# A change to a kernel

A Trainium2 kernel in raw Bass. Each change is traced through the code before it is run; then its result is given, and at the end why.

## The inputs

The reference program's inputs, by name, type and shape:

~~~text
x: float32 [16, 512, 256]
ctx_1024: float32 [16, 64, 256]
L0_ffn_w_gate: float32 [704, 256]
L0_ffn_w_up: float32 [704, 256]
L0_ffn_w_down: float32 [256, 704]
~~~

## The kernel

This version passes the check below. Parts that the changes do not touch are left out, as marked.

~~~python
from contextlib import ExitStack
import concourse.bass as bass
from concourse import mybir
ALU = mybir.AluOpType
ACT = mybir.ActivationFunctionType
F32 = mybir.dt.float32
F16 = mybir.dt.float16
BF16 = mybir.dt.bfloat16
I32 = mybir.dt.int32
AX_X = mybir.AxisListType.X
RMAX = bass.bass_isa.ReduceOp.max
P = 128
BLOCK = 16
LN_EPS = 1e-5
SCALE_FLOOR = 1e-12
SIXTH = 1.0 / 6.0
ROUNDER = float(2 ** 22)
ROUNDER_FLOOR = 1.5 * ROUNDER
TIES_DOWN = 1.0 - 2.0 ** -22
EXPONENT_BITS = 0x7F800000
class Place:
    def __init__(self, slot, turn, slots_per_turn, tiles_per_group):
        self.slot, self.turn = slot, turn
        self.per_tile, self.per_group = slots_per_turn, slots_per_turn // tiles_per_group
    def index(self, g):
        return g if self.turn is None else self.turn * self.per_group + g
    def tiles(self, n, each=1, plus=0):
        return self.sum(each * self.per_tile, each * n + plus)
    def groups(self, n, each=1, plus=0):
        return self.sum(each * self.per_group, each * n + plus)
    def sum(self, per_turn, fixed):
        if self.turn is None:
            return fixed
        assert fixed > 0, "a wait's count stays positive"
        return self.turn * per_turn + fixed
def wait(engine, semaphore, count):
    if not isinstance(count, int) or count > 0:
        engine.wait_ge(semaphore, count)
def xattn_fp4_ffn_kernel(nc, x, ctx_in, w_gate, w_up, w_down, out):
    B, S, D = x.shape
    V = ctx_in.shape[1]
    F = w_gate.shape[0]
    TPG = S // P
    TILES = B * TPG
    KC = D // P
    ZB = D // BLOCK
    HB = F // BLOCK
    FC = -(-F // P)
    FP = FC * P
    BANK = 512
    RING = 3
    SLOTS = RING * TPG
    assert TPG == 4 and D == 256 and V == 64 and F % BLOCK == 0 and 2 * F <= 3 * BANK
    FIRST = -11
    LOOP_FROM, TURNS = 5, (TILES - 11 - 5) // SLOTS
    LOOP_TO = LOOP_FROM + SLOTS * TURNS
    LAST = TILES + 1
    with ExitStack() as stack:
        def sb(name, shape, dtype=F32):
            return stack.enter_context(nc.sbuf_tensor(name, shape, dtype))
        def psum(name, words):
            return stack.enter_context(nc.psum_tensor(name, [P, words], F32))
        def sem(name):
            return stack.enter_context(nc.semaphore(name))
        gu_ps = psum("gu_ps", 3 * BANK)
        hT_ps = psum("hT_ps", 2 * BANK)
        down_ps = psum("down_ps", BANK)
# ... lines 68 to 72 left out
        WB = max(w_blocks)
        WF = WB * BLOCK
# ... lines 75 to 193 left out
        x1_ready = sem("x1_ready")
# ... lines 195 to 206 left out
        zT_saved = sem("zT_saved")
# ... lines 208 to 236 left out
        def is_tile(at, n):
            return at.turn is not None or 0 <= n < TILES
        def is_group(at, g):
            return at.turn is not None or 0 <= g < B
        def run(engine, slot_body):
            for s in range(FIRST, LOOP_FROM):
                slot_body(Place(s, None, SLOTS, TPG))
            with engine.Fori(0, TURNS) as turn:
                for s in range(LOOP_FROM, LOOP_FROM + SLOTS):
                    slot_body(Place(s, turn, SLOTS, TPG))
            for s in range(LOOP_TO, LAST + 1):
                slot_body(Place(s, None, SLOTS, TPG))
# ... lines 249 to 260 left out
        def _(sp):
            def load(at, g):
                if g >= RING:
                    wait(sp, x1_ready, at.groups(g - RING + 1))
                b = at.index(g)
                sp.dma_start(x_in[g % RING][:], x[b].rearrange("(p t) d -> p t d", t=TPG)).then_inc(x_loaded[g % RING], 16)
                sp.dma_start(ctx_rows[g % RING][:], ctx_in[b]).then_inc(ctx_loaded[g % RING], 16)
            def store(at, g):
                wait(sp, rows_ready, at.groups(g, TPG, TPG))
                sp.dma_start(out[at.index(g)].rearrange("(p t) d -> p t d", t=TPG),
                             x1[g % RING][:]).then_inc(rows_stored[g % RING], 16)
            flat = Place(0, None, SLOTS, TPG)
            full = F // P * P
            load(flat, 0)
            for n, w in enumerate((w_gate, w_up)):
                sp.dma_start(w_raw[n][:, 0:(FC - 1) * D].rearrange("p (c d) -> p c d", d=D),
                             w[0:full].rearrange("(c p) d -> p c d", p=P)).then_inc(w_loaded[n], 16)
                sp.dma_start(w_raw[n][0:F - full, (FC - 1) * D:FC * D], w[full:F]).then_inc(w_loaded[n], 16)
            sp.dma_start(w_raw[2][:].rearrange("p (c f) -> p c f", f=F),
                         w_down.rearrange("(c p) f -> p c f", p=P)).then_inc(w_loaded[2], 16)
            for g in range(1, 5):
                load(flat, g)
            turns = (B - 5) // RING
            with sp.Fori(0, turns) as turn:
                for g in range(RING):
                    at = Place(0, turn, SLOTS, TPG)
                    store(at, g)
                    load(at, g + 5)
            for g in range(turns * RING, B):
                store(flat, g)
                if g + 5 < B:
                    load(flat, g + 5)
            for b in range(RING):
                sp.wait_ge(rows_stored[b], 16 * len(range(b, B, RING)))
        @block.gpsimd
        def _(pool):
# ... lines 297 to 303 left out
            pool.tensor_copy(ident16[:], ident[:]).then_inc(ident16_ready, 1)
            def norm_factors(at, which, g):
                wait(pool, ln_var_ready[which], at.groups(g, 1, 1))
                wait(pool, xhat_ready if which == 0 else z_ready, at.groups(g))
                pool.tensor_tensor(ln_vareps[:], ln_var[which][:], eps_tile[:],
                                   ALU.add).then_inc(ln_vareps_ready[which], 1)
                wait(pool, ln_vareps_ready[which], at.groups(g, 1, 1))
                pool.tensor_tensor(ln_rstd[which][:], ln_vareps[:], minus_half[:],
                                   ALU.pow).then_inc(ln_rstd_ready[which], 1)
                wait(pool, ln_rstd_ready[which], at.groups(g, 1, 1))
                pool.tensor_tensor(ln_mr[:], ln_sums[which][:, :, 1], ln_rstd[which][:],
                                   ALU.mult).then_inc(ln_mr_ready[which], 1)
                wait(pool, ln_mr_ready[which], at.groups(g, 1, 1))
                pool.tensor_tensor(ln_shift[which][:], ln_mr[:], minus_half[:],
                                   ALU.mult).then_inc(ln_shift_ready[which], 1)
# ... lines 319 to 327 left out
            pool.wait_ge(half_ready, 1)
            def z_over_scale(at, g):
                wait(pool, z_inv_ready, at.groups(g, 1, 1))
                wait(pool, z_sum_ready, at.groups(g, 2))
                pool.tensor_tensor(z_v[:].rearrange("p t (j b) -> p t j b", b=ZB),
                                   z[:].rearrange("p t (j b) -> p t j b", b=ZB),
                                   z_inv[:].unsqueeze(2).broadcast_to((P, TPG, BLOCK, ZB)),
                                   ALU.mult).then_inc(z_v_ready, 1)
# ... lines 336 to 347 left out
            def out_factor(at, n):
                wait(pool, h_exp_ready, at.tiles(n, 1, 1))
                wait(pool, ffn_ready, at.tiles(n - 1))
                pool.tensor_tensor(h_out[n % 2][:], h_exp[n % 2][:], w_exp[:, 2:3], ALU.mult).then_inc(h_out_ready, 1)
            def add_rows(at, n):
                g, t = n // TPG, n % TPG
                wait(pool, ffn_ready, at.tiles(n, 1, 1))
                pool.tensor_tensor(x1[g % RING][:, t, :], ffn[:], x1[g % RING][:, t, :], ALU.add).then_inc(rows_ready, 1)
            def slot(at):
                s = at.slot
                kind = s % TPG
                if s == -10:
                    pool.wait_ge(w_topped, 3)
                    pool.partition_all_reduce(w_alltop[:], w_top[:], P, RMAX).then_inc(w_alltopped, 1)
                if s in (-10, -9, -8):
                    weight_over_scale(s + 10)
                if kind == 2 and is_group(at, (s + 10) // 4):
                    norm_factors(at, 0, (s + 10) // 4)
                if is_tile(at, s):
                    h_over_scale(at, s)
                if is_tile(at, s + 1):
                    gate_times_up(at, s + 1)
                if is_tile(at, s - 2):
                    add_rows(at, s - 2)
                if is_tile(at, s):
                    out_factor(at, s)
                if kind == 0 and is_group(at, (s + 4) // 4):
                    norm_factors(at, 1, (s + 4) // 4)
                if kind == 1 and is_group(at, (s + 3) // 4):
                    z_over_scale(at, (s + 3) // 4)
            run(pool, slot)
        @block.scalar
        def _(act):
            def weight_magnitude(i):
                n = w_blocks[i] * BLOCK
                act.wait_ge(w_v_ready, i + 1)
                wait(act, w_grid_ready, i - 1)
                act.activation(w_mag[i % 2][:, 0:n], w_v[i % 2][:, 0:n], ACT.Abs, scale=ROUNDER).then_inc(w_mag_ready, 1)
            def save_weight(i):
                for u in range(4):
                    hl, c = u // 2, u % 2
                    f = 4 * i + u
                    act.wait_ge(wT_ready, f + 1)
                    src = weight_bank(f)
                    if i < 2:
                        act.activation(by_block(wgu[:, hl, c, i * F:(i + 1) * F], HB),
                                       src[:, 0:F].rearrange("p (b j) -> p j b", j=BLOCK),
                                       ACT.Copy).then_inc(wT_saved, 1)
                    else:
                        act.activation(wd[:, hl, :, c * P:(c + 1) * P],
                                       src[:, 0:FP].rearrange("p (c n) -> p c n", n=P),
                                       ACT.Copy).then_inc(wT_saved, 1)
            def normalise_x(at, g):
                wait(act, ln_shift_ready[0], at.groups(g, 1, 1))
                wait(act, xhatT_ready, at.groups(g, 2, 0))
                for t in range(TPG):
                    last = act.activation(xhat[:, t, :], x_in[g % RING][:, t, :], ACT.Identity,
                                          bias=ln_shift[0][:, t:t + 1], scale=ln_rstd[0][:, t:t + 1])
                last.then_inc(xhat_ready, 1)
            def save_xhatT(at, g, half):
                wait(act, xhatT_ready, at.groups(g, 2, half + 1))
                wait(act, scores_ready, at.groups(g))
                act.activation(xhatT[:, 2 * half:2 * half + 2],
                               att_ps[half][:].rearrange("p (t c n) -> p t c n", t=2, c=KC),
                               ACT.Copy).then_inc(xhatT_saved, 1)
            def save_ctxT(at, g):
                wait(act, ctxT_ready, at.groups(g, 1, 1))
                wait(act, scores_ready, at.groups(g))
                act.activation(ctxT[:], ctxT_view().rearrange("p (c v) -> p c v", c=KC),
                               ACT.Copy).then_inc(ctxT_saved, 1)
            def exps(at, g):
                wait(act, s_diff_ready, at.groups(g, 1, 1))
                wait(act, probsT_ready, at.groups(g))
                wait(act, p_sum_ready, at.groups(g))
                act.activation(probs[:], s_diff[:], ACT.Exp).then_inc(probs_ready, 1)
            def save_probsT(at, g):
                wait(act, probsT_ready, at.groups(g, 1, 1))
                wait(act, mixed_ready, at.groups(g, 2, 0))
                act.activation(probsT[:], att_ps[0][0:V, :].rearrange("v (t n) -> v t n", t=TPG),
                               ACT.Copy).then_inc(probsT_saved, 1)
            def normalise_x1(at, g):
                wait(act, ln_shift_ready[1], at.groups(g, 1, 1))
                wait(act, z_v_ready, at.groups(g))
                wait(act, z_max_ready, at.groups(g))
                for t in range(TPG):
                    last = act.activation(by_block(z[:, t, :], ZB),
                                          x1[g % RING][:, t, :].rearrange("p (b j) -> p j b", j=BLOCK),
                                          ACT.Identity, bias=ln_shift[1][:, t:t + 1],
                                          scale=ln_rstd[1][:, t:t + 1])
                last.then_inc(z_ready, 1)
            def z_magnitude(at, g):
                wait(act, z_v_ready, at.groups(g, 1, 1))
                wait(act, z_grid_ready, at.groups(g, 2))
                act.activation(z_mag[:].rearrange("p t d -> p (t d)"), z_v[:].rearrange("p t d -> p (t d)"), ACT.Abs,
                               scale=ROUNDER).then_inc(z_mag_ready, 1)
            def save_zT(at, g, half):
                wait(act, zT_ready, at.groups(g, 2, half + 1))
                wait(act, up_ready, at.tiles(TPG * (g - 1)))
                act.activation(zT[g % RING][:, 2 * half:2 * half + 2].rearrange("p t h c n -> p (t h c n)"),
                               att_ps[1][:].bitcast(F16), ACT.Copy).then_inc(zT_saved, 1)
            def silu_of_gate(at, n):
                wait(act, gate_ready, at.tiles(n, 1, 1))
                wait(act, h_ready, at.tiles(n))
                act.activation(silu[:], gu_ps[:, 0:F], ACT.Silu, scale=w_exp[:, 0:1]).then_inc(silu_ready, 1)
            def save_up(at, n):
                wait(act, up_ready, at.tiles(n, 1, 1))
                wait(act, h_ready, at.tiles(n))
                act.activation(up[:], gu_ps[:, F:2 * F], ACT.Copy, scale=w_exp[:, 1:2]).then_inc(up_saved, 1)
# ... lines 456 to 460 left out
            def h_magnitude(at, n):
                wait(act, h_v_ready, at.tiles(n, 1, 1))
                wait(act, h_grid_ready, at.tiles(n - 1))
                act.activation(h_mag[n % 2][:], h_v[n % 2][:], ACT.Abs, scale=ROUNDER).then_inc(h_mag_ready, 1)
            def scale_down(at, n):
                wait(act, down_ready, at.tiles(n, 1, 1))
                wait(act, h_out_ready, at.tiles(n, 1, 1))
                wait(act, rows_ready, at.tiles(n))
                act.activation(ffn[:], down_ps[:, 0:D], ACT.Copy, scale=h_out[n % 2][:]).then_inc(ffn_ready, 1)
            def slot(at):
                s = at.slot
                kind = s % TPG
                if s in (-10, -9, -8):
                    weight_magnitude(s + 10)
                if s in (-8, -7, -6):
                    save_weight(s + 8)
                for hl in (0, 1):
                    if is_tile(at, s - 2):
                        save_hT(at, s - 2, hl)
                if kind == 1 and is_group(at, (s + 7) // 4):
                    save_xhatT(at, (s + 7) // 4, 0)
                    save_xhatT(at, (s + 7) // 4, 1)
                if kind == 2 and is_group(at, (s + 2) // 4):
                    z_magnitude(at, (s + 2) // 4)
                if is_tile(at, s + 1):
                    silu_of_gate(at, s + 1)
                    save_up(at, s + 1)
                if kind == 1 and is_group(at, (s + 7) // 4):
                    save_ctxT(at, (s + 7) // 4)
                if kind == 3 and is_group(at, (s + 5) // 4):
                    save_probsT(at, (s + 5) // 4)
                if is_tile(at, s):
                    h_magnitude(at, s)
                if is_tile(at, s - 2):
                    scale_down(at, s - 2)
                if kind == 2 and is_group(at, (s + 2) // 4):
                    save_zT(at, (s + 2) // 4, 0)
                if kind == 2 and is_group(at, (s + 6) // 4):
                    exps(at, (s + 6) // 4)
                if kind == 3 and is_group(at, (s + 1) // 4):
                    save_zT(at, (s + 1) // 4, 1)
                if kind == 3 and is_group(at, (s + 9) // 4):
                    normalise_x(at, (s + 9) // 4)
                if kind == 0 and is_group(at, (s + 4) // 4):
                    normalise_x1(at, (s + 4) // 4)
            run(act, slot)
        @block.vector
        def _(dve):
            def weight_scales():
                for n in (0, 1):
                    dve.memset(w_raw[n][F % P:P, (FC - 1) * D:FC * D], 0.0).then_inc(pads_ready, 1)
                dve.memset(wq_hl[2][:, :, :, F:FP], 0.0).then_inc(pads_ready, 1)
                dve.memset(h_hl[:, :, F:FP], 0.0).then_inc(pads_ready, 1)
                for i in range(3):
                    nb = w_blocks[i]
                    dve.wait_ge(w_loaded[i], 32 if i < 2 else 16)
                    if i < 2:
                        dve.wait_ge(pads_ready, i + 1)
# ... lines 519 to 530 left out
                for i in range(3):
                    nb = w_blocks[i]
                    dve.wait_ge(w_recip, i + 1)
                    dve.tensor_scalar(w_inv[:, i, 0:nb], w_inv[:, i, 0:nb], TIES_DOWN, None,
                                      ALU.mult).then_inc(w_inverted, 1)
            def weight_pair_scales():
                dve.wait_ge(w_alltopped, 1)
                dve.tensor_scalar(w_exp[:].bitcast(I32), w_alltop[:].bitcast(I32), EXPONENT_BITS, None,
                                  ALU.bitwise_and).then_inc(w_exp_ready, 1)
                dve.wait_ge(w_exp_ready, 1)
                dve.reciprocal(w_expinv[:], w_exp[:]).then_inc(w_expinv_ready, 1)
                dve.wait_ge(w_expinv_ready, 1)
                for i in range(3):
                    nb = w_blocks[i]
                    dve.tensor_scalar(w_scale_hi[:, i, 0:nb], w_scale[:, i, 0:nb], w_expinv[:, i:i + 1], None,
                                      ALU.mult).then_inc(w_hi_scaled, 1)
                for i in range(3):
                    nb = w_blocks[i]
                    dve.wait_ge(w_hi_scaled, i + 1)
                    dve.scalar_tensor_tensor(w_scale_lo[:, i, 0:nb], w_scale[:, i, 0:nb], w_expinv[:, i:i + 1],
                                             w_scale_hi[:, i, 0:nb], ALU.mult, ALU.subtract).then_inc(w_lo_scaled, 1)
            def weight_pairs(i):
                n = w_blocks[i] * BLOCK
                chunks = FC if i < 2 else KC
                blocks = w_blocks[i] // chunks
                dve.wait_ge(w_mag_ready, i + 1)
                dve.wait_ge(w_v_ready, i + 1)
                dve.scalar_tensor_tensor(w_sum[:, 0:n], w_mag[i % 2][:, 0:n], ROUNDER_FLOOR, w_v[i % 2][:, 0:n], ALU.max,
                                         ALU.add).then_inc(w_sum_ready, 1)
                dve.wait_ge(w_sum_ready, i + 1)
                dve.scalar_tensor_tensor(w_grid[:, 0:n], w_mag[i % 2][:, 0:n], ROUNDER_FLOOR, w_sum[:, 0:n], ALU.max,
                                         ALU.subtract).then_inc(w_grid_ready, 1)
                dve.wait_ge(w_grid_ready, i + 1)
                dve.wait_ge(w_lo_scaled, i + 1)
                if i == 2:
                    dve.wait_ge(pads_ready, 3)
                for hl, part in enumerate((w_scale_hi, w_scale_lo)):
                    scale = part[:, i, 0:w_blocks[i]].rearrange("p (c b) -> p c b", c=chunks)
                    pair = wq_hl[i][:, hl, :, 0:blocks * BLOCK]
                    last = dve.tensor_tensor(pair.rearrange("p c (j b) -> p c b j", b=blocks),
                                             w_grid[:, 0:n].rearrange("p (c b j) -> p c b j", c=chunks, j=BLOCK),
                                             scale.unsqueeze(3).broadcast_to((P, chunks, blocks, BLOCK)), ALU.mult)
                last.then_inc(w_pair_ready, 1)
            def moments(at, which, g):
                src = x_in[g % RING] if which == 0 else x1[g % RING]
                if which == 0:
                    wait(dve, x_loaded[g % RING], at.sum(16, 16 * (g // RING + 1)))
                else:
                    wait(dve, x1_ready, at.groups(g, 1, 1))
                wait(dve, ln_shift_ready[which], at.groups(g))
                for t in range(TPG):
                    last = dve.bn_stats(ln_stats[:, t, :], src[:, t, :])
                last.then_inc(ln_stats_ready[which], 1)
                count = at.groups(g, 1, 1)
                even, odd = ln_stats[:, :, 0:3], ln_stats[:, :, 3:6]
                wait(dve, ln_stats_ready[which], count)
                dve.tensor_tensor(ln_diff[:], even[:, :, 1], odd[:, :, 1], ALU.subtract).then_inc(ln_diff_ready[which], 1)
                dve.tensor_tensor(ln_sums[which][:], even, odd, ALU.add).then_inc(ln_sums_ready[which], 1)
                wait(dve, ln_diff_ready[which], count)
                dve.scalar_tensor_tensor(ln_between[:], ln_diff[:], 0.25, ln_diff[:], ALU.mult,
                                         ALU.mult).then_inc(ln_between_ready[which], 1)
                wait(dve, ln_between_ready[which], count)
                dve.scalar_tensor_tensor(ln_var[which][:], ln_sums[which][:, :, 2], 1.0 / D, ln_between[:], ALU.mult,
                                         ALU.add).then_inc(ln_var_ready[which], 1)
            def score_max(at, g):
                wait(dve, scores_ready, at.groups(g, 1, 1))
                dve.tensor_reduce(s_max[:], scores_view(), AX_X, ALU.max).then_inc(s_max_ready, 1)
            def score_diff(at, g):
                wait(dve, s_max_ready, at.groups(g, 1, 1))
                wait(dve, probs_ready, at.groups(g))
                dve.tensor_tensor(s_diff[:], scores_view(), s_max[:].unsqueeze(2).broadcast_to((P, TPG, V)),
                                  ALU.subtract).then_inc(s_diff_ready, 1)
            def prob_sum(at, g):
                wait(dve, probs_ready, at.groups(g, 1, 1))
                dve.tensor_reduce(p_sum[:], probs[:], AX_X, ALU.add).then_inc(p_sum_ready, 1)
            def prob_inverse(at, g):
                wait(dve, p_sum_ready, at.groups(g, 1, 1))
                dve.reciprocal(p_inv[:], p_sum[:]).then_inc(p_inv_ready, 1)
            def add_attention(at, g, t):
                wait(dve, mixed_ready, at.groups(g, 2, t // 2 + 1))
                if t == 0:
                    wait(dve, p_inv_ready, at.groups(g, 1, 1))
                    if g >= RING:
                        wait(dve, rows_stored[g % RING], at.sum(16, 16 * (g // RING)))
                last = dve.scalar_tensor_tensor(x1[g % RING][:, t, :], att_ps[t // 2][:, (t % 2) * D:(t % 2 + 1) * D],
                                                p_inv[:, t:t + 1], x_in[g % RING][:, t, :], ALU.mult, ALU.add)
                if t == TPG - 1:
                    last.then_inc(x1_ready, 1)
            def z_block_max(at, g):
                wait(dve, z_ready, at.groups(g, 1, 1))
                dve.tensor_reduce(z_max[:], z[:].rearrange("p t (j b) -> p t b j", b=ZB), AX_X, ALU.max,
                                  apply_absolute_value=True).then_inc(z_max_ready, 1)
            def z_block_scale(at, g):
                wait(dve, z_max_ready, at.groups(g, 1, 1))
                dve.tensor_scalar(z_scale[:], z_max[:], SIXTH, SCALE_FLOOR, ALU.mult,
                                  ALU.max).then_inc(z_scale_ready, 1)
            def z_block_inverse(at, g):
                wait(dve, z_scale_ready, at.groups(g, 1, 1))
                wait(dve, z_v_ready, at.groups(g))
                dve.reciprocal(z_inv[:], z_scale[:]).then_inc(z_inv_ready, 1)
            def z_scale_high(at, g):
                wait(dve, z_scale_ready, at.groups(g, 1, 1))
                dve.tensor_copy(z_scale_hi[:], z_scale[:]).then_inc(z_hi_scale_ready, 1)
            def z_scale_low(at, g):
                wait(dve, z_hi_scale_ready, at.groups(g, 1, 1))
                dve.tensor_tensor(z_scale_lo[:], z_scale[:], z_scale_hi[:], ALU.subtract).then_inc(z_lo_scale_ready, 1)
            def z_round(at, g, half):
                two = slice(2 * half, 2 * half + 2)
                wait(dve, z_mag_ready, at.groups(g, 1, 1))
                dve.scalar_tensor_tensor(z_sum[:, two, :], z_mag[:, two, :], ROUNDER_FLOOR, z_v[:, two, :], ALU.max,
                                         ALU.add).then_inc(z_sum_ready, 1)
                wait(dve, z_sum_ready, at.groups(g, 2, half + 1))
                dve.scalar_tensor_tensor(z_grid[:, two, :], z_mag[:, two, :], ROUNDER_FLOOR, z_sum[:, two, :], ALU.max,
                                         ALU.subtract).then_inc(z_grid_ready, 1)
            def z_pairs(at, g, half):
                two = slice(2 * half, 2 * half + 2)
                wait(dve, z_grid_ready, at.groups(g, 2, half + 1))
                wait(dve, z_lo_scale_ready, at.groups(g, 1, 1))
                wait(dve, zT_ready, at.groups(g, 2, half - 1))
                for hl, part in enumerate((z_scale_hi, z_scale_lo)):
                    last = dve.tensor_tensor(z_hl[:, two, hl, :].rearrange("p t (j b) -> p t j b", b=ZB),
                                             z_grid[:, two, :].rearrange("p t (j b) -> p t j b", b=ZB),
                                             part[:, two, :].unsqueeze(2).broadcast_to((P, 2, BLOCK, ZB)), ALU.mult)
                last.then_inc(z_pair_ready, 1)
            def h_block_max(at, n):
                wait(dve, h_ready, at.tiles(n, 1, 1))
                dve.tensor_reduce(h_max[:], h[n % 2][:].rearrange("p (j b) -> p b j", b=HB), AX_X, ALU.max,
                                  apply_absolute_value=True).then_inc(h_max_ready, 1)
            def h_block_scale(at, n):
                wait(dve, h_max_ready, at.tiles(n, 1, 1))
                dve.tensor_scalar(h_scale[n % 2][:], h_max[:], SIXTH, SCALE_FLOOR, ALU.mult,
                                  ALU.max).then_inc(h_scale_ready, 1)
# ... lines 663 to 665 left out
            def h_row_top(at, n):
                dve.tensor_reduce(h_top[:], h_scale[n % 2][:], AX_X, ALU.max).then_inc(h_top_ready, 1)
            def h_row_exponent(at, n):
                wait(dve, h_top_ready, at.tiles(n, 1, 1))
                wait(dve, h_out_ready, at.tiles(n - 1))
                dve.tensor_scalar(h_exp[n % 2][:].bitcast(I32), h_top[:].bitcast(I32), EXPONENT_BITS, None,
                                  ALU.bitwise_and).then_inc(h_exp_ready, 1)
            def h_row_exponent_inverse(at, n):
                wait(dve, h_exp_ready, at.tiles(n, 1, 1))
                dve.reciprocal(h_expinv[:], h_exp[n % 2][:]).then_inc(h_expinv_ready, 1)
            def h_scale_high(at, n):
                wait(dve, h_expinv_ready, at.tiles(n, 1, 1))
                dve.tensor_scalar(h_scale_hi[n % 2][:], h_scale[n % 2][:], h_expinv[:], None,
                                  ALU.mult).then_inc(h_hi_scale_ready, 1)
            def h_scale_low(at, n):
                wait(dve, h_hi_scale_ready, at.tiles(n, 1, 1))
                dve.scalar_tensor_tensor(h_scale_lo[n % 2][:], h_scale[n % 2][:], h_expinv[:],
                                         h_scale_hi[n % 2][:], ALU.mult, ALU.subtract).then_inc(h_lo_scale_ready, 1)
            def h_round_up(at, n):
                wait(dve, h_mag_ready, at.tiles(n, 1, 1))
                dve.scalar_tensor_tensor(h_sum[:], h_mag[n % 2][:], ROUNDER_FLOOR, h_v[n % 2][:], ALU.max,
                                         ALU.add).then_inc(h_sum_ready, 1)
# ... lines 688 to 691 left out
            def h_pair(at, n, hl):
                if hl == 0:
                    wait(dve, h_grid_ready, at.tiles(n, 1, 1))
                    if n == 0:
                        dve.wait_ge(pads_ready, 4)
                else:
                    wait(dve, h_lo_scale_ready, at.tiles(n, 1, 1))
                wait(dve, hT_ready, at.tiles(n, 2, hl - 1))
                part = h_scale_lo if hl else h_scale_hi
                dve.tensor_tensor(by_block(h_hl[:, hl, 0:F], HB), by_block(h_grid[:], HB),
                                  part[n % 2][:].unsqueeze(1).broadcast_to((P, BLOCK, HB)),
                                  ALU.mult).then_inc(h_lo_ready if hl else h_hi_ready, 1)
            def slot(at):
                s = at.slot
                kind = s % TPG
                now, before = is_tile(at, s), is_tile(at, s - 1)
                adding = kind == 0 and is_group(at, (s + 4) // 4)
                scaling = kind == 1 and is_group(at, (s + 3) // 4)
                if kind == 1 and is_group(at, (s + 11) // 4) and s < 0:
                    moments(at, 0, (s + 11) // 4)
                if s == FIRST:
                    weight_scales()
                if s == -10:
                    weight_pair_scales()
                if s in (-9, -8, -7):
                    weight_pairs(s + 9)
                if now:
                    h_block_max(at, s)
                if before:
                    h_round_up(at, s - 1)
                if now:
                    h_block_scale(at, s)
                if before:
                    h_round_back(at, s - 1)
                if now:
                    h_block_inverse(at, s)
                if before:
                    h_pair(at, s - 1, 0)
                if now:
                    h_row_top(at, s)
                if before:
                    h_pair(at, s - 1, 1)
                if kind == 2 and is_group(at, (s + 2) // 4):
                    z_round(at, (s + 2) // 4, 0)
                    z_pairs(at, (s + 2) // 4, 0)
                if kind == 3 and is_group(at, (s + 1) // 4):
                    z_round(at, (s + 1) // 4, 1)
                    z_pairs(at, (s + 1) // 4, 1)
                if kind == 3 and is_group(at, (s + 5) // 4):
                    prob_sum(at, (s + 5) // 4)
                if scaling:
                    z_block_max(at, (s + 3) // 4)
                if adding:
                    add_attention(at, (s + 4) // 4, 0)
                if now:
                    h_row_exponent(at, s)
                if adding:
                    add_attention(at, (s + 4) // 4, 1)
                if scaling:
                    z_block_scale(at, (s + 3) // 4)
                if kind == 3 and is_group(at, (s + 5) // 4):
                    prob_inverse(at, (s + 5) // 4)
                if now:
                    h_row_exponent_inverse(at, s)
                if adding:
                    add_attention(at, (s + 4) // 4, 2)
                if scaling:
                    z_block_inverse(at, (s + 3) // 4)
                if kind == 2 and is_group(at, (s + 6) // 4):
                    score_max(at, (s + 6) // 4)
                if now:
                    h_scale_high(at, s)
                if adding:
                    add_attention(at, (s + 4) // 4, 3)
                if scaling:
                    z_scale_high(at, (s + 3) // 4)
                if kind == 2 and is_group(at, (s + 6) // 4):
                    score_diff(at, (s + 6) // 4)
                if now:
                    h_scale_low(at, s)
                if scaling:
                    z_scale_low(at, (s + 3) // 4)
                if adding:
                    moments(at, 1, (s + 4) // 4)
                if kind == 1 and is_group(at, (s + 11) // 4) and s >= 0:
                    moments(at, 0, (s + 11) // 4)
            run(dve, slot)
        @block.tensor
        def _(pe):
            def transpose_weight(i):
                pe.wait_ge(w_pair_ready, i + 1)
                for u in range(4):
                    hl, c = u // 2, u % 2
                    f = 4 * i + u
                    wait(pe, wT_saved, f - 4)
                    for m in range(FC):
                        src = wq_hl[i][:, hl, m, c * P:(c + 1) * P] if i < 2 else wq_hl[i][:, hl, c, m * P:(m + 1) * P]
                        last = pe.transpose(weight_bank(f)[:, m * P:(m + 1) * P], src, ident16[:])
                    last.then_inc(wT_ready, 1)
            def transpose_xhat(at, g, half):
                wait(pe, xhat_ready, at.groups(g, 1, 1))
                wait(pe, x1_ready, at.groups(g))
                for t in (0, 1):
                    for c in range(KC):
                        o = (t * KC + c) * P
                        last = pe.transpose(att_ps[half][:, o:o + P], xhat[:, 2 * half + t, c * P:(c + 1) * P], ident[:])
                last.then_inc(xhatT_ready, 1)
            def await_ctx(at, g):
                wait(pe, ctx_loaded[g % RING], at.sum(16, 16 * (g // RING + 1)))
                wait(pe, xhatT_saved, at.groups(g, 2, 2))
            def transpose_ctx(at, g):
                for c in range(KC):
                    last = pe.transpose(ctxT_view()[:, c * V:(c + 1) * V], ctx_rows[g % RING][:, c * P:(c + 1) * P],
                                        ident[0:V, 0:V])
                last.then_inc(ctxT_ready, 1)
            def score(at, g):
                wait(pe, ctxT_saved, at.groups(g, 1, 1))
                wait(pe, xhatT_saved, at.groups(g, 2, 2))
                for t in range(TPG):
                    for c in range(KC):
                        last = pe.matmul(scores_view()[:, t, :], xhatT[:, t, c, :], ctxT[:, c, :],
                                         start=(c == 0), stop=(c == KC - 1))
                last.then_inc(scores_ready, 1)
            def transpose_probs(at, g):
                wait_apart(pe, probs_ready, at.groups(g, 1, 1))
                for t in range(TPG):
                    last = pe.transpose(att_ps[0][0:V, t * P:(t + 1) * P], probs[:, t, :], ident[:])
                last.then_inc(probsT_ready, 1)
            def mix(at, g, half):
                if half == 0:
                    wait(pe, probsT_saved, at.groups(g, 1, 1))
                else:
                    wait(pe, zT_saved, at.groups(g, 2))
                for t in (0, 1):
                    last = pe.matmul(att_ps[half][:, t * D:(t + 1) * D], probsT[:, 2 * half + t, :],
                                     ctx_rows[g % RING][:], start=True, stop=True)
                last.then_inc(mixed_ready, 1)
            def transpose_z(at, g, half):
                wait(pe, z_pair_ready, at.groups(g, 2, half + 1))
                if half == 0:
                    wait(pe, x1_ready, at.groups(g, 1, 1))
                else:
                    wait(pe, zT_saved, at.groups(g, 2, 1))
                for t in (0, 1):
                    for hl in (0, 1):
                        for c in range(KC):
                            o = ((t * 2 + hl) * KC + c) * P
                            last = pe.transpose(att_ps[1][:].bitcast(F16)[:, o:o + P],
                                                z_hl[:, 2 * half + t, hl, c * P:(c + 1) * P], ident16[:])
                last.then_inc(zT_ready, 1)
            PAIRS = ((0, 0), (0, 1), (1, 0))
            def gate_and_up(at, n):
                g, t = n // TPG, n % TPG
                wait(pe, zT_saved, at.groups(g, 2, t // 2 + 1))
                for bank in range(3):
                    lo, hi = bank * BANK, min((bank + 1) * BANK, 2 * F)
                    wait(pe, silu_ready if bank == 0 else up_saved, at.tiles(n))
                    for k, (c, (a, b)) in enumerate([(c, p) for c in range(KC) for p in PAIRS]):
                        last = pe.matmul(gu_ps[:, lo:hi], zT[g % RING][:, t, a, c, :], wgu[:, b, c, lo:hi],
# ... lines 851 to 854 left out
            def transpose_h(at, n, hl):
                wait(pe, h_lo_ready if hl else h_hi_ready, at.tiles(n, 1, 1))
                wait(pe, hT_saved, at.tiles(n, 2, hl - 1))
                for c in range(FC):
                    last = pe.transpose(hT_bank(hl)[:, c * P:(c + 1) * P], h_hl[:, hl, c * P:(c + 1) * P], ident16[:])
                last.then_inc(hT_ready, 1)
# ... lines 861 to 863 left out
                for a, b in PAIRS:
                    wait(pe, hT_saved, at.tiles(n, 2, a + 1))
                    for c in range(FC):
                        last = pe.matmul(down_ps[:, 0:D], hT[n % 2][:, a, c, :], wd[:, b, c, :],
                                         start=(k == 0), stop=(k == 3 * FC - 1))
                        k += 1
                last.then_inc(down_ready, 1)
            def slot(at):
                s = at.slot
                kind = s % TPG
                if s == FIRST:
                    pe.wait_ge(ident_ready, 1)
                if s == -9:
                    pe.wait_ge(ident16_ready, 1)
                if s in (-9, -8, -7):
                    transpose_weight(s + 9)
                if s == -1:
                    pe.wait_ge(wT_saved, 12)
                if is_tile(at, s + 1):
                    gate_and_up(at, s + 1)
                if kind == 3 and is_group(at, (s + 5) // 4):
                    transpose_probs(at, (s + 5) // 4)
                if kind == 1 and is_group(at, (s + 7) // 4):
                    await_ctx(at, (s + 7) // 4)
                if is_tile(at, s - 2):
                    down(at, s - 2)
                if kind == 1 and is_group(at, (s + 7) // 4):
                    transpose_ctx(at, (s + 7) // 4)
                if is_tile(at, s - 1):
                    transpose_h(at, s - 1, 0)
                    transpose_h(at, s - 1, 1)
                if kind == 1 and is_group(at, (s + 7) // 4):
                    score(at, (s + 7) // 4)
                if kind == 2 and is_group(at, (s + 2) // 4):
                    transpose_z(at, (s + 2) // 4, 0)
                if kind == 3 and is_group(at, (s + 1) // 4):
                    transpose_z(at, (s + 1) // 4, 1)
                if kind == 3 and is_group(at, (s + 5) // 4):
                    mix(at, (s + 5) // 4, 0)
                    mix(at, (s + 5) // 4, 1)
                if kind == 0 and is_group(at, (s + 8) // 4):
                    transpose_xhat(at, (s + 8) // 4, 0)
                    transpose_xhat(at, (s + 8) // 4, 1)
            run(pe, slot)
_INS = ['x', 'ctx_1024', 'L0_ffn_w_gate', 'L0_ffn_w_up', 'L0_ffn_w_down']
_OUTS = [((16, 512, 256), 'float32')]
def kernel(**inputs):
    import numpy as _np
    import concourse.bacc as _bacc
    from concourse import mybir as _mybir
    from concourse.bass_utils import run_bass_kernel_spmd as _run
    nc = _bacc.Bacc("TRN2", target_bir_lowering=False, num_devices=1)
    arrays, args = {}, []
    for name in _INS:
        a = _np.ascontiguousarray(inputs[name])
        arrays[f"in_{name}_dram"] = a
        args.append(nc.dram_tensor(f"in_{name}_dram", a.shape, _mybir.dt.from_np(a.dtype), kind="ExternalInput").ap())
    for i, (shape, dtype) in enumerate(_OUTS):
        dt = _mybir.dt.from_np(_np.dtype(dtype))
        args.append(nc.dram_tensor(f"out_{i}_dram", shape, dt, kind="ExternalOutput").ap())
# ... lines 924 to 927 left out
~~~

## The check

Each version is built for the chip and then run in the instruction-level simulator with its race detector on. The run must end, and the outputs must be finite and agree with the reference within bounds. A version can fail by a data race, a semaphore race, a deadlock, NaN or inf, wrong values, a read of memory that it has not written, or a refusal by the build. The simulator fills memory that was never written with NaN and refuses most reads of bytes that still belong to an earlier tile.

## Change 1, to the kernel above

~~~diff
--- before.py
+++ after.py
@@ -51,8 +51,8 @@
     RING = 3
     SLOTS = RING * TPG
     assert TPG == 4 and D == 256 and V == 64 and F % BLOCK == 0 and 2 * F <= 3 * BANK
-    FIRST = -11
-    LOOP_FROM, TURNS = 5, (TILES - 11 - 5) // SLOTS
+    FIRST = -12
+    LOOP_FROM, TURNS = 4, (TILES - 12 - 4) // SLOTS
     LOOP_TO = LOOP_FROM + SLOTS * TURNS
     LAST = TILES + 1
     with ExitStack() as stack:
@@ -361,8 +361,6 @@
                     pool.partition_all_reduce(w_alltop[:], w_top[:], P, RMAX).then_inc(w_alltopped, 1)
                 if s in (-10, -9, -8):
                     weight_over_scale(s + 10)
-                if kind == 2 and is_group(at, (s + 10) // 4):
-                    norm_factors(at, 0, (s + 10) // 4)
                 if is_tile(at, s):
                     h_over_scale(at, s)
                 if is_tile(at, s + 1):
@@ -371,10 +369,12 @@
                     add_rows(at, s - 2)
                 if is_tile(at, s):
                     out_factor(at, s)
+                if kind == 1 and is_group(at, (s + 11) // 4):
+                    norm_factors(at, 0, (s + 11) // 4)
+                if kind == 3 and is_group(at, (s + 5) // 4):
+                    norm_factors(at, 1, (s + 5) // 4)
                 if kind == 0 and is_group(at, (s + 4) // 4):
-                    norm_factors(at, 1, (s + 4) // 4)
-                if kind == 1 and is_group(at, (s + 3) // 4):
-                    z_over_scale(at, (s + 3) // 4)
+                    z_over_scale(at, (s + 4) // 4)
             run(pool, slot)
         @block.scalar
         def _(act):
@@ -472,37 +472,37 @@
                 kind = s % TPG
                 if s in (-10, -9, -8):
                     weight_magnitude(s + 10)
-                if s in (-8, -7, -6):
-                    save_weight(s + 8)
+                if s in (-9, -8, -7):
+                    save_weight(s + 9)
                 for hl in (0, 1):
                     if is_tile(at, s - 2):
                         save_hT(at, s - 2, hl)
+                if kind == 0 and is_group(at, (s + 8) // 4):
+                    save_xhatT(at, (s + 8) // 4, 0)
+                    save_xhatT(at, (s + 8) // 4, 1)
+                if kind == 0 and is_group(at, (s + 4) // 4):
+                    normalise_x1(at, (s + 4) // 4)
+                if kind == 1 and is_group(at, (s + 3) // 4):
+                    z_magnitude(at, (s + 3) // 4)
                 if kind == 1 and is_group(at, (s + 7) // 4):
-                    save_xhatT(at, (s + 7) // 4, 0)
-                    save_xhatT(at, (s + 7) // 4, 1)
-                if kind == 2 and is_group(at, (s + 2) // 4):
-                    z_magnitude(at, (s + 2) // 4)
+                    exps(at, (s + 7) // 4)
+                if kind == 2 and is_group(at, (s + 6) // 4):
+                    save_probsT(at, (s + 6) // 4)
+                if kind == 3 and is_group(at, (s + 9) // 4):
+                    normalise_x(at, (s + 9) // 4)
                 if is_tile(at, s + 1):
                     silu_of_gate(at, s + 1)
                     save_up(at, s + 1)
-                if kind == 1 and is_group(at, (s + 7) // 4):
-                    save_ctxT(at, (s + 7) // 4)
-                if kind == 3 and is_group(at, (s + 5) // 4):
-                    save_probsT(at, (s + 5) // 4)
+                if kind == 0 and is_group(at, (s + 8) // 4):
+                    save_ctxT(at, (s + 8) // 4)
+                if kind == 2 and is_group(at, (s + 2) // 4):
+                    save_zT(at, (s + 2) // 4, 0)
                 if is_tile(at, s):
                     h_magnitude(at, s)
                 if is_tile(at, s - 2):
                     scale_down(at, s - 2)
-                if kind == 2 and is_group(at, (s + 2) // 4):
-                    save_zT(at, (s + 2) // 4, 0)
-                if kind == 2 and is_group(at, (s + 6) // 4):
-                    exps(at, (s + 6) // 4)
                 if kind == 3 and is_group(at, (s + 1) // 4):
                     save_zT(at, (s + 1) // 4, 1)
-                if kind == 3 and is_group(at, (s + 9) // 4):
-                    normalise_x(at, (s + 9) // 4)
-                if kind == 0 and is_group(at, (s + 4) // 4):
-                    normalise_x1(at, (s + 4) // 4)
             run(act, slot)
         @block.vector
         def _(dve):
@@ -705,20 +705,24 @@
                 s = at.slot
                 kind = s % TPG
                 now, before = is_tile(at, s), is_tile(at, s - 1)
-                adding = kind == 0 and is_group(at, (s + 4) // 4)
-                scaling = kind == 1 and is_group(at, (s + 3) // 4)
-                if kind == 1 and is_group(at, (s + 11) // 4) and s < 0:
-                    moments(at, 0, (s + 11) // 4)
+                scaling = kind == 0 and is_group(at, (s + 4) // 4)
+                adding = kind == 3 and is_group(at, (s + 5) // 4)
+                if kind == 0 and is_group(at, (s + 12) // 4) and s < 0:
+                    moments(at, 0, (s + 12) // 4)
                 if s == FIRST:
                     weight_scales()
                 if s == -10:
                     weight_pair_scales()
-                if s in (-9, -8, -7):
-                    weight_pairs(s + 9)
+                if s in (-10, -9, -8):
+                    weight_pairs(s + 10)
                 if now:
                     h_block_max(at, s)
+                if kind == 1 and is_group(at, (s + 7) // 4):
+                    score_max(at, (s + 7) // 4)
                 if before:
                     h_round_up(at, s - 1)
+                if kind == 1 and is_group(at, (s + 7) // 4):
+                    score_diff(at, (s + 7) // 4)
                 if now:
                     h_block_scale(at, s)
                 if before:
@@ -731,50 +735,46 @@
                     h_row_top(at, s)
                 if before:
                     h_pair(at, s - 1, 1)
+                if kind == 1 and is_group(at, (s + 3) // 4):
+                    z_round(at, (s + 3) // 4, 0)
+                    z_pairs(at, (s + 3) // 4, 0)
                 if kind == 2 and is_group(at, (s + 2) // 4):
-                    z_round(at, (s + 2) // 4, 0)
-                    z_pairs(at, (s + 2) // 4, 0)
-                if kind == 3 and is_group(at, (s + 1) // 4):
-                    z_round(at, (s + 1) // 4, 1)
-                    z_pairs(at, (s + 1) // 4, 1)
-                if kind == 3 and is_group(at, (s + 5) // 4):
-                    prob_sum(at, (s + 5) // 4)
+                    z_round(at, (s + 2) // 4, 1)
+                    z_pairs(at, (s + 2) // 4, 1)
+                if kind == 2 and is_group(at, (s + 6) // 4):
+                    prob_sum(at, (s + 6) // 4)
                 if scaling:
-                    z_block_max(at, (s + 3) // 4)
+                    z_block_max(at, (s + 4) // 4)
                 if adding:
-                    add_attention(at, (s + 4) // 4, 0)
+                    add_attention(at, (s + 5) // 4, 0)
                 if now:
                     h_row_exponent(at, s)
                 if adding:
-                    add_attention(at, (s + 4) // 4, 1)
+                    add_attention(at, (s + 5) // 4, 1)
                 if scaling:
-                    z_block_scale(at, (s + 3) // 4)
-                if kind == 3 and is_group(at, (s + 5) // 4):
-                    prob_inverse(at, (s + 5) // 4)
+                    z_block_scale(at, (s + 4) // 4)
+                if kind == 2 and is_group(at, (s + 6) // 4):
+                    prob_inverse(at, (s + 6) // 4)
                 if now:
                     h_row_exponent_inverse(at, s)
                 if adding:
-                    add_attention(at, (s + 4) // 4, 2)
+                    add_attention(at, (s + 5) // 4, 2)
                 if scaling:
-                    z_block_inverse(at, (s + 3) // 4)
-                if kind == 2 and is_group(at, (s + 6) // 4):
-                    score_max(at, (s + 6) // 4)
+                    z_block_inverse(at, (s + 4) // 4)
                 if now:
                     h_scale_high(at, s)
                 if adding:
-                    add_attention(at, (s + 4) // 4, 3)
+                    add_attention(at, (s + 5) // 4, 3)
                 if scaling:
-                    z_scale_high(at, (s + 3) // 4)
-                if kind == 2 and is_group(at, (s + 6) // 4):
-                    score_diff(at, (s + 6) // 4)
+                    z_scale_high(at, (s + 4) // 4)
                 if now:
                     h_scale_low(at, s)
                 if scaling:
-                    z_scale_low(at, (s + 3) // 4)
+                    z_scale_low(at, (s + 4) // 4)
                 if adding:
-                    moments(at, 1, (s + 4) // 4)
-                if kind == 1 and is_group(at, (s + 11) // 4) and s >= 0:
-                    moments(at, 0, (s + 11) // 4)
+                    moments(at, 1, (s + 5) // 4)
+                if kind == 0 and is_group(at, (s + 12) // 4) and s >= 0:
+                    moments(at, 0, (s + 12) // 4)
             run(dve, slot)
         @block.tensor
         def _(pe):
@@ -790,7 +790,10 @@
                     last.then_inc(wT_ready, 1)
             def transpose_xhat(at, g, half):
                 wait(pe, xhat_ready, at.groups(g, 1, 1))
-                wait(pe, x1_ready, at.groups(g))
+                if half == 0:
+                    wait(pe, x1_ready, at.groups(g))
+                else:
+                    wait(pe, zT_saved, at.groups(g - 1, 2))
                 for t in (0, 1):
                     for c in range(KC):
                         o = (t * KC + c) * P
@@ -821,17 +824,18 @@
                 if half == 0:
                     wait(pe, probsT_saved, at.groups(g, 1, 1))
                 else:
-                    wait(pe, zT_saved, at.groups(g, 2))
+                    wait(pe, zT_saved, at.groups(g, 2, -1))
                 for t in (0, 1):
                     last = pe.matmul(att_ps[half][:, t * D:(t + 1) * D], probsT[:, 2 * half + t, :],
                                      ctx_rows[g % RING][:], start=True, stop=True)
                 last.then_inc(mixed_ready, 1)
             def transpose_z(at, g, half):
                 wait(pe, z_pair_ready, at.groups(g, 2, half + 1))
-                if half == 0:
+                if half == 0 or (at.turn is None and g == B - 1):
                     wait(pe, x1_ready, at.groups(g, 1, 1))
+                    wait(pe, zT_saved, at.groups(g, 2, half))
                 else:
-                    wait(pe, zT_saved, at.groups(g, 2, 1))
+                    wait(pe, x1_ready, at.groups(g, 1, 2))
                 for t in (0, 1):
                     for hl in (0, 1):
                         for c in range(KC):
@@ -873,37 +877,37 @@
                 kind = s % TPG
                 if s == FIRST:
                     pe.wait_ge(ident_ready, 1)
-                if s == -9:
+                if s == -10:
                     pe.wait_ge(ident16_ready, 1)
-                if s in (-9, -8, -7):
-                    transpose_weight(s + 9)
+                if s in (-10, -9, -8):
+                    transpose_weight(s + 10)
                 if s == -1:
                     pe.wait_ge(wT_saved, 12)
                 if is_tile(at, s + 1):
                     gate_and_up(at, s + 1)
-                if kind == 3 and is_group(at, (s + 5) // 4):
-                    transpose_probs(at, (s + 5) // 4)
-                if kind == 1 and is_group(at, (s + 7) // 4):
-                    await_ctx(at, (s + 7) // 4)
+                if kind == 2 and is_group(at, (s + 2) // 4):
+                    transpose_z(at, (s + 2) // 4, 0)
+                if kind == 0 and is_group(at, (s + 8) // 4):
+                    await_ctx(at, (s + 8) // 4)
                 if is_tile(at, s - 2):
                     down(at, s - 2)
-                if kind == 1 and is_group(at, (s + 7) // 4):
-                    transpose_ctx(at, (s + 7) // 4)
+                if kind == 0 and is_group(at, (s + 8) // 4):
+                    transpose_ctx(at, (s + 8) // 4)
                 if is_tile(at, s - 1):
                     transpose_h(at, s - 1, 0)
                     transpose_h(at, s - 1, 1)
+                if kind == 0 and is_group(at, (s + 8) // 4):
+                    score(at, (s + 8) // 4)
                 if kind == 1 and is_group(at, (s + 7) // 4):
-                    score(at, (s + 7) // 4)
-                if kind == 2 and is_group(at, (s + 2) // 4):
-                    transpose_z(at, (s + 2) // 4, 0)
+                    transpose_probs(at, (s + 7) // 4)
+                if kind == 2 and is_group(at, (s + 6) // 4):
+                    mix(at, (s + 6) // 4, 0)
+                    mix(at, (s + 6) // 4, 1)
                 if kind == 3 and is_group(at, (s + 1) // 4):
                     transpose_z(at, (s + 1) // 4, 1)
-                if kind == 3 and is_group(at, (s + 5) // 4):
-                    mix(at, (s + 5) // 4, 0)
-                    mix(at, (s + 5) // 4, 1)
-                if kind == 0 and is_group(at, (s + 8) // 4):
-                    transpose_xhat(at, (s + 8) // 4, 0)
-                    transpose_xhat(at, (s + 8) // 4, 1)
+                if kind == 3 and is_group(at, (s + 9) // 4):
+                    transpose_xhat(at, (s + 9) // 4, 0)
+                    transpose_xhat(at, (s + 9) // 4, 1)
             run(pe, slot)
 _INS = ['x', 'ctx_1024', 'L0_ffn_w_gate', 'L0_ffn_w_up', 'L0_ffn_w_down']
 _OUTS = [((16, 512, 256), 'float32')]
~~~

### Trace

1. The diff, in its order.
   - Constants: FIRST -12, LOOP_FROM 4, TURNS (TILES-12-4)//SLOTS.
   - Pool: norm_factors 0 and 1 and z_over_scale move one slot earlier; norm_factors 0 goes to the slot's end.
   - Act: save_weight, the x and z work, exps, save_probsT and normalise_x1 change slot or place.
   - DVE: moments, weight_pairs, scores, z work, prob work and add_attention move one slot earlier.
   - PE: waits on att_ps[1] change in transpose_xhat, mix and transpose_z; weight transposes, attention work and transpose_z are reordered.
   - No new buffer, operand or semaphore.

2. Loop constants. B=16, TILES=64, SLOTS=12, so TURNS=48//12=4 and LOOP_TO=52. Flat slots are -12..3 and 52..65. The last loop slots are 48..51: moments(0) at 48 gives 60//4=15, norm_factors 0 at 49 gives 15, transpose_xhat at 51 gives 15. All are below 16. The step of 12 preserves n%2 and g%3.

3. Does an in-loop count violate `assert fixed > 0`? At s=4: rows_ready n=2 gives 2; hT_saved n=3, hl=0 gives 5. At s=6: mix g=3 gives 2*3-1=5, transpose_z g=2 gives zT_saved 4, save_zT g=2 gives up_ready 4. At s=7: transpose_xhat g=4 gives 6, and add_attention g=3 meets `if g >= RING` with count 16. All positive.

4. att_ps[1] on PE. Start, `transpose_ctx` apart: xhat(0) -9, mix(0) -6, xhat(1) -5, z(0,0) and then mix(1) at -2, z(0,1) and then xhat(2) at -1. Steady state, `transpose_ctx` apart: z(k,0), mix(k+1,1), z(k,1), xhat(k+2,1), z(k+1,0).
   - mix(k+1,1) must follow the save of z(k,0), which is zT_saved 2k+1. `at.groups(g, 2, -1)` at g=k+1 is 2k+1. For g=0 it is -1 and skipped; xhat(0) preceded, and score waited for ctxT_saved 1 and xhatT_saved 2.
   - z(k,1) must follow add_attention(k+1): x1_ready k+2, which is `at.groups(g, 1, 2)`. The removed zT_saved 2g+1 wait is already met by the preceding mix.
   - xhat(k+2,1) needs zT_saved 2k+2; `at.groups(g - 1, 2)` gives 2(k+1). For g=1 the count is 0, and half 0 has already waited x1_ready 1 for mix(0,1).
   - z(k+1,0) overwrites xhat(k+2,1); score(k+2), earlier on PE, waited xhatT_saved 2(k+2)+2.

5. The tail. z(14,1) at 55 waits x1_ready 16, reached by add_attention(15) at 55. z(15,0) at 58 has no xhat(16) before it; its new zT_saved 30 wait covers z(14,1). z(15,1) at 59 is flat, so `g == B - 1` selects x1_ready 16 and zT_saved 31 instead of an impossible 17. The tail neither hangs nor lets z(15,1) overtake the save.

6. att_ps[0]: xhat(g,0) waits x1_ready g, after mix(g-1,0) is read. transpose_probs(g) at 4g-7 comes after score(g) waited for the xhat saves. mix(g,0) waits probsT_saved g+1. Each bank handover has a wait.

7. Can the moved z(k,1) wait close a cycle? At s=4k-1 it needs DVE add_attention(k+1). That needs mixed_ready from PE slot 4k-2 and p_inv from DVE 4k-2. mix(k+1,1) there needs save_zT(k,0) from Act 4k-2, after save_up and save_probsT(k+1), whose transposes PE issued at 4k-3. DVE's own h_pair waits hT_ready of the tile before, transposed one slot earlier. rows_stored is behind rows_ready 4(k-1), whose last row is added at 4k-3. No edge returns to z(k,1).

8. Act waits now early in a slot. normalise_x1(g) at 4g-4 needs norm_factors 1 at pool 4g-5, fed by DVE moments at the end of 4g-5. exps(g) at 4g-7 needs score_diff, early in the same DVE slot; what precedes it needs h and h_mag from slot s-1 and the score at 4g-8. z_magnitude(g) at 4g-3 needs z_v from pool 4g-4; pool needs z_inv from DVE 4g-4, which needs normalise_x1 early in Act 4g-4. Acyclic.

9. Prologue. DVE: moments(0,0), weight_scales at -12; pair scales and weight_pairs(0) at -10. Pool -10 supplies w_alltopped and w_v, Act -10 w_mag. PE transposes weights at -10..-8, Act saves at -9..-7. transpose_weight(1) waits wT_saved at most 3; transpose_weight(2) at most 7, saved at Act -8. xhat(0) comes after transpose_weight(1) at -9, with normalise_x(0) after save_weight(0). This order resolves. weight_bank is not printed, but `wait(pe, wT_saved, f - 4)` fits a depth of five and weight transposes keep their PE order against xhat, ctx and score.

10. Does norm_factors(0,0), now at -11, read constants too early? It formerly followed the wait for w_topped 3. `pool.wait_ge(half_ready, 1)` remains before the run; the writers of eps_tile and minus_half are left out. Nothing printed makes either depend on weight work, so this remains a small uncertainty.

11. SBUF reuse. z_hl half 0 at 4g-3 waits zT_ready 2g-1 (z(g-1,0) at 4g-6), half 1 waits 2g. z_v waits z_sum_ready 2g, z_mag waits z_grid_ready 2g, s_diff waits probs_ready g, probsT waits mixed_ready 2g, xhat waits xhatT_ready 2g. ln_sums waits ln_shift_ready; shared ln_stats keeps the adjacent-slot order on DVE. These counts cover the previous generation.

12. Loads. load(g+5) follows store(g), whose rows finish at 4g+5; moments(0,g+5) is at 4g+8. load(4) needs x1_ready 2 at -1, used at 4. SP cannot hold up its own condition.

13. Scores. scores_view and ctxT_view are left out. transpose_ctx(g) at 4g-8 follows transpose_probs(g-1), which waited probs_ready g, hence score_diff(g-1). transpose_ctx stays after down and save_ctxT before scale_down. DVE score reads still run beside the next PE slot's gate, down and transpose_h, as before; the Trainium skill's PSUM page counts collisions by bank and quadrant, and the unseen placement prevents full proof here.

14. Weighing: no printed line yields a race or an impossible count. The riskiest new access is transpose_z(g,1) writing att_ps[1] after mix(g+1,1), closed by `wait(pe, x1_ready, at.groups(g, 1, 2))`, with the last group treated separately. Residual doubt lies in hidden bank views and constant setup. The forecast is that the version passes.

Verdict before the run: it passes the check (chance of passing: 87 in 100).

### Result

The version passed the check.

## Why change 1 passed

A near version deadlocked:

~~~text
DeadlockException: Deadlock detected!
simulate(): machine quiescent with 60 timeline(s) still parked — deadlock:
  core 0 I-1793: parked on SemWait { wait: SyncWait { sync_type: semaphore, id: 157, ant_name: Some("scores_ready"), wait_mode: sem_ge_imm, wait_value: Some(1), wait_reg: None }, receive_overhead_ns: 7 }
  core 0 I-214: parked on SemWait { wait: SyncWait { sync_type: semaphore, id: 143, ant_name: Some("ln2_var_ready"), wait_mode: sem_ge_imm, wait_value: Some(1), wait_reg: None }, receive_overhead_ns: 35 }
[cut]
~~~

From that version to this one:

~~~diff
--- before.py
+++ after.py
@@ -473,6 +473,6 @@
                 if s in (-10, -9, -8):
                     weight_magnitude(s + 10)
-                if s in (-8, -7, -6):
-                    save_weight(s + 8)
+                if s in (-9, -8, -7):
+                    save_weight(s + 9)
                 for hl in (0, 1):
                     if is_tile(at, s - 2):
~~~

Issue order in the prologue is the fragile place. The change moves `transpose_ctx` and `score` for group 0 to PE slot -8, behind `transpose_weight(2)`. Act runs `save_ctxT` for group 0 in its own slot -8, waiting for `ctxT_ready` 1.

`transpose_weight(2)` covers f = 8 to 11, and `wait(pe, wT_saved, f - 4)` asks for 4 to 7. With `if s in (-9, -8, -7):` and `save_weight(s + 9)`, Act issues `save_weight(1)` at the front of slot -8. It needs `wT_ready` 8, supplied by PE slot -9, so `wT_saved` reaches 8 before `save_ctxT` blocks.

In the near version `save_weight(s + 8)` puts only `save_weight(0)` there. PE gets past f = 8 and stops at f = 9, needing `wT_saved` 5. `save_weight(1)` sits in Act slot -7, behind `save_ctxT`, which needs the transposes PE has not reached. The printed waits fit: `scores_ready` 1 is `score_max` for group 0, and `ln2_var_ready` 1 is likely the pool's second `norm_factors`, further downstream. The PE and Act waits of the cycle are not in the printed part. The rule is the code's own: each engine passes its waits in program order.

The trace in hindsight. The forecast was right. Step 9 decided it: it places the saves at Act -9 to -7 and finds that `transpose_weight(2)` needs at most 7, "saved at Act -8". Recounted, f = 11 gives 7 and `save_weight(1)` raises the count to 8. It does not name the edge from `save_ctxT` back to PE slot -8, the one the near version closes into a cycle, and step 14 calls another place the riskiest. None of them is false.

The bank depth in step 9 leaned on the left-out `weight_bank`, step 10 on left-out constant setup, step 13 on left-out views. The pass settles these for the checker. For the chip the simulator settles nothing; not run.

To carry over. When work is moved to earlier slots of a prologue shared by several in-order engines, list for each slot the waits standing ahead of each producer, one-time setup work included, and check that no engine blocks on work queued behind a count it must itself supply later.
